# Step scheduling of a fused decoder layer: placement of the cross-attention weight loads on the sync queue, and the step offset of the Vector engine's per-sequence tasks

A Trainium2 kernel in raw Bass, reviewed for correctness before it was run.

## The reference

~~~python
import numpy as np
import jax
import jax.numpy as jnp
def _softmax(x, axis=-1):
    return jax.nn.softmax(x, axis=axis)
def _gelu(x):
    return jax.nn.gelu(x, approximate=True)
def _silu(x):
    return jax.nn.silu(x)
def _sigmoid(x):
    return jax.nn.sigmoid(x)
def _layernorm(x, axis=-1, eps=1e-05):
    m = jnp.mean(x, axis=axis, keepdims=True)
    v = jnp.var(x, axis=axis, keepdims=True)
    return (x - m) / jnp.sqrt(v + eps)
def _scatter_add(tgt, idx, src, axis=0):
    return tgt.at[idx].add(src)
def _segment_sum(src, seg, n):
    return jax.ops.segment_sum(src, seg, n)
kernel_name = 'mk_decoder_postln_d1_seqx_r8_1d619e'
def setup_inputs(seed: int=0):
    np.random.seed(seed)
    _w = jnp.asarray
    def _rec_inputs():
        import jax
        import jax.numpy as jnp
        _rk = jax.random.key(seed)
        x = 7.22e-05 + 1 * jax.random.normal(jax.random.fold_in(_rk, 1), (4, 256, 128), jnp.float32)
        _lenS = 256 - jax.random.randint(jax.random.fold_in(_rk, 7), (4,), 0, max(1, 256 // 4) + 1, jnp.int32)
        _lenS2 = 256 - jax.random.randint(jax.random.fold_in(_rk, 8), (4,), 0, max(1, 256 // 4) + 1, jnp.int32)
        _ctx_1024P = jax.random.normal(jax.random.fold_in(_rk, 11), (4, 16, 128), jnp.float32)
        _ctx_1024c = jax.random.dirichlet(jax.random.fold_in(_rk, 511), 0.3 * jnp.ones((16,), jnp.float32), (4, 256))
        _ctx_1024t = jnp.einsum('bsk,bkd->bsd', _ctx_1024c, _ctx_1024P)
        _ctx_1024t = _ctx_1024t * jax.lax.rsqrt(jnp.mean(jnp.square(_ctx_1024t)) + 1e-12) * 0.953939
        ctx_1024 = 4.13588e-05 + 0.999923 * (_ctx_1024t + 0.3 * jax.random.normal(jax.random.fold_in(_rk, 611), (4, 256, 128), jnp.float32))
        return (x, ctx_1024)
    x, ctx_1024 = _rec_inputs()
    def _L0_attn_setup():
        import jax, jax.numpy as jnp
        import numpy as np
        B, S, D = (2, 256, 128)
        H = 16
        HD = D // H
        WINDOW = 128
        SCALE = HD ** (-0.5)
        def _local_mask(seq_len):
            idx = jnp.arange(seq_len)
            band = jnp.abs(idx[:, None] - idx[None, :]) <= WINDOW // 2
            return jnp.where(band, 0.0, -jnp.inf).astype(jnp.float32)
        key = jax.random.key(seed)
        ks = jax.random.split(key, 5)
        x = jax.random.normal(ks[0], (B, S, D), dtype=jnp.float32)
        w_qkv = jax.random.normal(ks[1], (D, 3 * D), dtype=jnp.float32) * D ** (-0.5)
        b_qkv = jax.random.normal(ks[2], (3 * D,), dtype=jnp.float32) * 0.02
        w_out = jax.random.normal(ks[3], (D, D), dtype=jnp.float32) * D ** (-0.5)
        b_out = jax.random.normal(ks[4], (D,), dtype=jnp.float32) * 0.02
        return {'x': x, 'w_qkv': w_qkv, 'b_qkv': b_qkv, 'w_out': w_out, 'b_out': b_out}
    _L0_attn_all = _L0_attn_setup()
    _L0_attn_in = {k: v for k, v in _L0_attn_all.items() if k in ('w_qkv', 'b_qkv', 'w_out', 'b_out')}
    del _L0_attn_all
    def _L0_xattn_setup():
        import jax, jax.numpy as jnp
        import numpy as np
        D_MODEL = 128
        NUM_HEADS = 16
        HEAD_DIM = D_MODEL // NUM_HEADS
        MAX_SEQ = 64
        def rope_tables(seq_len, dim):
            inv_freq = 1.0 / 10000.0 ** (jnp.arange(0, dim, 2, dtype=jnp.float32) / dim)
            t = jnp.arange(seq_len, dtype=jnp.float32)
            freqs = jnp.einsum('i,j->ij', t, inv_freq)
            emb = jnp.concatenate([freqs, freqs], axis=-1)
            return (jnp.cos(emb), jnp.sin(emb))
        def rotate_half(x):
            x1, x2 = jnp.split(x, 2, axis=-1)
            return jnp.concatenate([-x2, x1], axis=-1)
        key = jax.random.key(seed)
        ks = jax.random.split(key, 12)
        B, S, D = (16, 64, D_MODEL)
        s = 1.0 / np.sqrt(D)
        inp = {'query': jax.random.normal(ks[0], (B, S, D), jnp.float32), 'key': jax.random.normal(ks[1], (B, S, D), jnp.float32), 'value': jax.random.normal(ks[2], (B, S, D), jnp.float32), 'Wq': jax.random.normal(ks[3], (D, D), jnp.float32) * s, 'bq': jnp.zeros((D,), jnp.float32), 'Wk': jax.random.normal(ks[4], (D, D), jnp.float32) * s, 'bk': jnp.zeros((D,), jnp.float32), 'Wv': jax.random.normal(ks[5], (D, D), jnp.float32) * s, 'bv': jnp.zeros((D,), jnp.float32), 'Wo': jax.random.normal(ks[6], (D, D), jnp.float32) * s, 'bo': jnp.zeros((D,), jnp.float32)}
        return inp
    _L0_xattn_all = _L0_xattn_setup()
    _L0_xattn_in = {k: v for k, v in _L0_xattn_all.items() if k in ('Wq', 'bq', 'Wk', 'bk', 'Wv', 'bv', 'Wo', 'bo')}
    del _L0_xattn_all
    def _L0_ffn_setup():
        import jax, jax.numpy as jnp
        import numpy as np
        D_MODEL = 128
        N_EXPERTS = 16
        TOP_K = 2
        EXPERT_DIM = 128
        SHARED_DIM = 256
        B, T = (2, 128)
        key = jax.random.key(seed)
        ks = jax.random.split(key, 7)
        std = 0.02
        return {'x': jax.random.normal(ks[0], (B, T, D_MODEL), dtype=jnp.float32), 'router_w': jax.random.normal(ks[1], (N_EXPERTS, D_MODEL), dtype=jnp.float32) * std, 'gate_up_w': jax.random.normal(ks[2], (N_EXPERTS, D_MODEL, 2 * EXPERT_DIM), dtype=jnp.float32) * std, 'down_w': jax.random.normal(ks[3], (N_EXPERTS, EXPERT_DIM, D_MODEL), dtype=jnp.float32) * std, 'shared_gate_w': jax.random.normal(ks[4], (SHARED_DIM, D_MODEL), dtype=jnp.float32) * std, 'shared_up_w': jax.random.normal(ks[5], (SHARED_DIM, D_MODEL), dtype=jnp.float32) * std, 'shared_down_w': jax.random.normal(ks[6], (D_MODEL, SHARED_DIM), dtype=jnp.float32) * std}
    _L0_ffn_all = _L0_ffn_setup()
    _L0_ffn_in = {k: v for k, v in _L0_ffn_all.items() if k in ('router_w', 'gate_up_w', 'down_w', 'shared_gate_w', 'shared_up_w', 'shared_down_w')}
    del _L0_ffn_all
    return {'x': x, 'ctx_1024': ctx_1024, 'L0_attn_w_qkv': _L0_attn_in['w_qkv'], 'L0_attn_b_qkv': _L0_attn_in['b_qkv'], 'L0_attn_w_out': _L0_attn_in['w_out'], 'L0_attn_b_out': _L0_attn_in['b_out'], 'L0_xattn_Wq': _L0_xattn_in['Wq'], 'L0_xattn_bq': _L0_xattn_in['bq'], 'L0_xattn_Wk': _L0_xattn_in['Wk'], 'L0_xattn_bk': _L0_xattn_in['bk'], 'L0_xattn_Wv': _L0_xattn_in['Wv'], 'L0_xattn_bv': _L0_xattn_in['bv'], 'L0_xattn_Wo': _L0_xattn_in['Wo'], 'L0_xattn_bo': _L0_xattn_in['bo'], 'L0_ffn_router_w': _L0_ffn_in['router_w'], 'L0_ffn_gate_up_w': _L0_ffn_in['gate_up_w'], 'L0_ffn_down_w': _L0_ffn_in['down_w'], 'L0_ffn_shared_gate_w': _L0_ffn_in['shared_gate_w'], 'L0_ffn_shared_up_w': _L0_ffn_in['shared_up_w'], 'L0_ffn_shared_down_w': _L0_ffn_in['shared_down_w']}
def reference(x, ctx_1024, L0_attn_w_qkv, L0_attn_b_qkv, L0_attn_w_out, L0_attn_b_out, L0_xattn_Wq, L0_xattn_bq, L0_xattn_Wk, L0_xattn_bk, L0_xattn_Wv, L0_xattn_bv, L0_xattn_Wo, L0_xattn_bo, L0_ffn_router_w, L0_ffn_gate_up_w, L0_ffn_down_w, L0_ffn_shared_gate_w, L0_ffn_shared_up_w, L0_ffn_shared_down_w):
    import jax
    import jax.numpy as jnp
    def _L0_attn_ref(x, w_qkv, b_qkv, w_out, b_out):
        import jax, jax.numpy as jnp
        import numpy as np
        B, S, D = (2, 256, 128)
        H = 16
        HD = D // H
        WINDOW = 128
        SCALE = HD ** (-0.5)
        def _local_mask(seq_len):
            idx = jnp.arange(seq_len)
            band = jnp.abs(idx[:, None] - idx[None, :]) <= WINDOW // 2
            return jnp.where(band, 0.0, -jnp.inf).astype(jnp.float32)
        b, s, _ = x.shape
        qkv = x @ w_qkv + b_qkv
        qkv = qkv.reshape(b, s, 3, H, HD).transpose(2, 0, 3, 1, 4)
        q, k, v = (qkv[0], qkv[1], qkv[2])
        mask = _local_mask(s)
        scores = jnp.einsum('bhqd,bhkd->bhqk', q, k) * SCALE + mask
        attn = jax.nn.softmax(scores, axis=-1)
        out = jnp.einsum('bhqk,bhkd->bhqd', attn, v)
        out = out.transpose(0, 2, 1, 3).reshape(b, s, D)
        return out @ w_out + b_out
    def _L0_xattn_ref(query, key, value, Wq, bq, Wk, bk, Wv, bv, Wo, bo):
        import jax, jax.numpy as jnp
        import numpy as np
        D_MODEL = 128
        NUM_HEADS = 16
        HEAD_DIM = D_MODEL // NUM_HEADS
        MAX_SEQ = 64
        def rope_tables(seq_len, dim):
            inv_freq = 1.0 / 10000.0 ** (jnp.arange(0, dim, 2, dtype=jnp.float32) / dim)
            t = jnp.arange(seq_len, dtype=jnp.float32)
            freqs = jnp.einsum('i,j->ij', t, inv_freq)
            emb = jnp.concatenate([freqs, freqs], axis=-1)
            return (jnp.cos(emb), jnp.sin(emb))
        def rotate_half(x):
            x1, x2 = jnp.split(x, 2, axis=-1)
            return jnp.concatenate([-x2, x1], axis=-1)
        B, S, D = query.shape
        H, Hd = (NUM_HEADS, HEAD_DIM)
        scale = Hd ** (-0.5)
        def proj(x, W, b):
            y = jnp.einsum('bsd,ed->bse', x, W) + b
            return y.reshape(B, S, H, Hd).transpose(0, 2, 1, 3)
        q = proj(query, Wq, bq)
        k = proj(key, Wk, bk)
        v = proj(value, Wv, bv)
        cos, sin = rope_tables(S, Hd)
        cos = cos[None, None]
        sin = sin[None, None]
        q = q * cos + rotate_half(q) * sin
        k = k * cos + rotate_half(k) * sin
        attn = jnp.einsum('bhqd,bhkd->bhqk', q, k) * scale
        attn_w = jax.nn.softmax(attn, axis=-1)
        out = jnp.einsum('bhqk,bhkd->bhqd', attn_w, v)
        out = out.transpose(0, 2, 1, 3).reshape(B, S, D)
        out = jnp.einsum('bsd,ed->bse', out, Wo) + bo
        return out
    def _L0_ffn_ref(x, router_w, gate_up_w, down_w, shared_gate_w, shared_up_w, shared_down_w):
        import jax, jax.numpy as jnp
        import numpy as np
        D_MODEL = 128
        N_EXPERTS = 16
        TOP_K = 2
        EXPERT_DIM = 128
        SHARED_DIM = 256
        B, T = (2, 128)
        Bb, Tt, C = x.shape
        N = Bb * Tt
        E = gate_up_w.shape[0]
        logits = jnp.einsum('btc,ec->bte', x, router_w)
        top_vals, top_idx = jax.lax.top_k(logits, TOP_K)
        gates = jax.nn.sigmoid(top_vals)
        xf = x.reshape(N, C)
        sel = top_idx.reshape(N, TOP_K)
        gw = gates.reshape(N, TOP_K)
        w_full = jnp.zeros((N, E), dtype=x.dtype).at[jnp.arange(N)[:, None], sel].add(gw)
        gu = jnp.einsum('nc,ech->neh', xf, gate_up_w)
        gate, up = jnp.split(gu, 2, axis=-1)
        h = jax.nn.silu(gate) * up
        out_all = jnp.einsum('neh,ehc->nec', h, down_w)
        moe = jnp.einsum('ne,nec->nc', w_full, out_all).reshape(Bb, Tt, C)
        sg = jnp.einsum('btc,sc->bts', x, shared_gate_w)
        su = jnp.einsum('btc,sc->bts', x, shared_up_w)
        shared = jnp.einsum('bts,cs->btc', jax.nn.silu(sg) * su, shared_down_w)
        return moe + shared
    x = _layernorm(x + _L0_attn_ref(x, L0_attn_w_qkv, L0_attn_b_qkv, L0_attn_w_out, L0_attn_b_out), axis=-1)
    x = _layernorm(x + _L0_xattn_ref(x, ctx_1024, ctx_1024, L0_xattn_Wq, L0_xattn_bq, L0_xattn_Wk, L0_xattn_bk, L0_xattn_Wv, L0_xattn_bv, L0_xattn_Wo, L0_xattn_bo), axis=-1)
    x = _layernorm(x + _L0_ffn_ref(x, L0_ffn_router_w, L0_ffn_gate_up_w, L0_ffn_down_w, L0_ffn_shared_gate_w, L0_ffn_shared_up_w, L0_ffn_shared_down_w), axis=-1)
    return x
_drawn_inputs = setup_inputs
def setup_inputs(seed=0):
    import zlib
    import numpy as np
    out = dict(_drawn_inputs(seed))
    spreads = {'L0_xattn_bq': (0.0, 0.44),
     'L0_xattn_bk': (0.0, 0.8),
     'L0_xattn_bv': (0.0, 0.1),
     'L0_xattn_bo': (0.0, 0.1)}
    factors = {'L0_attn_b_qkv': 2.899,
     'L0_attn_b_out': 3.066,
     'L0_ffn_router_w': 8.0,
     'L0_ffn_gate_up_w': 8.0,
     'L0_ffn_down_w': 8.0,
     'L0_ffn_shared_gate_w': 6.973,
     'L0_ffn_shared_up_w': 6.757,
     'L0_ffn_shared_down_w': 6.748}
    for name, (base, spread) in spreads.items():
        noise = np.random.default_rng([zlib.crc32(name.encode()), seed]).standard_normal(out[name].shape)
        drawn = base * np.exp(spread * noise) if base else spread * noise
        out[name] = jnp.asarray(drawn.astype(out[name].dtype))
    for name, factor in factors.items():
        out[name] = (out[name] * factor).astype(out[name].dtype)
    return out
~~~

## The kernel before

This version passed the check below.

Parts that the change does not touch are left out, as marked.

~~~python
from contextlib import ExitStack
import numpy as np
import concourse.bass as bass
from concourse import mybir
F32 = mybir.dt.float32
F32R = mybir.dt.float32r
BF16 = mybir.dt.bfloat16
U32 = mybir.dt.uint32
ALU = mybir.AluOpType
ACT = mybir.ActivationFunctionType
AX = mybir.AxisListType
B, S, D, H, HD = 4, 256, 128, 16, 8
WINDOW = 128
HALF = WINDOW // 2
N_TOK = B * S
P = 128
NT = S // P
E, TOP_K, F = 16, 2, 128
NSH = 2
NE = E + NSH
EPS = 1e-5
SCALE = float(HD) ** -0.5
BAND = P + HALF
MASKED = -1e30
NJ = 2 * B
NPART = 3
ZERO0, NM0 = 64, 96
KS_ROWS, KT_ROWS = 96, 99
AHEAD = 23
VW = 32
CH = 512
NC = N_TOK // CH
PT_RING, W_RING = 8, 6
DOWN_LAG = 3
H_RING = DOWN_LAG + 1
GU_CH = 2 * 2 * F
MOE0 = NJ * H
LAST = MOE0 + NC * NE + 8
BQ, BK, BV, XQ, XQS, XK, XKS, XV = range(8)
WQ, WQS, WK, WKS, WV, WO = range(6)
def is_local(j):
    return j < B
def tasks_at(n):
    out = []
    for j in range(NJ):
        at = {"q": -40, "q_hi": -39, "q_mid": -38, "v": -29, "stack": -31} if is_local(j) else \
             {"v": -29, "q": -34, "q_hi": -33, "q_mid": -31, "stack": -30}
        at.update({"neg_max": H - AHEAD, "nm_turn": H - AHEAD + 3, "o_even": 10, "o_odd": 18,
                   "norm0": 20, "norm1": 22, "o_turn": 24, "proj": 26, "ln": 27, "y_turn": 29})
# ... lines 50 to 56 left out
STEPS = range(-48, LAST)
A_TASKS = [t for n in STEPS for t in tasks_at(n) if t[0] in ("q", "k", "v", "nm_turn")]
K_ORDER = [j for n in STEPS for name, j in tasks_at(n) if name == ("q" if is_local(j) else "k")]
E_TASKS = [t for n in STEPS for t in tasks_at(n) if t[0] in ("norm0", "norm1", "o_turn", "proj", "y_turn", "route",
# ... lines 61 to 63 left out
def decoder_layer(nc, t, scratch_parts, scratch_w, out):
    ctx = ExitStack()
    with ctx:
        def sb(name, shape, dt=F32):
            return ctx.enter_context(nc.sbuf_tensor(name, shape, dt))
        def sem(name):
            return ctx.enter_context(nc.semaphore(name))
        def bank(name):
            return ctx.enter_context(nc.psum_tensor(name, [P, 512], F32))
# ... lines 73 to 121 left out
        spare = q_stack[0][:, :, :].rearrange("p h s -> p (h s)").bitcast(F32).rearrange("p (a b c) -> p a b c",
                                                                                          a=2, b=2)
        silu, h_raw = spare[:, 0], spare[:, 1]
        h_w = sb("h_w", [P, H_RING, CH])
        spare = k_stack[0][:, 0:8, :].rearrange("p h s -> p (h s)").bitcast(F32).rearrange("p (a n d) -> p a n d",
                                                                                          a=2, d=D)
        z3, y3 = spare[:, 0], spare[:, 1]
        stats3, mean_var3 = sb("stats3", [P, 4, 6]), sb("mean_var3", [P, 4, 2])
        var_eps3, rstd3 = sb("var_eps3", [P, 4]), sb("rstd3", [P, 4])
        half_neg3 = sb("half_neg3", [P, 4])
        ps_s = [bank("ps_s0"), bank("ps_s1")]
        ps_t = [bank("ps_t0"), bank("ps_t1")]
        ps_o = [bank("ps_o0"), bank("ps_o1")]
        ps_a, ps_e = bank("ps_a"), bank("ps_e")
        ld_first, ld_v, ld_cross, ld_tok = sem("ld_first"), sem("ld_v"), sem("ld_cross"), sem("ld_tok")
        masks_ready = sem("masks_ready")
        ld_gu, ld_down = [sem("ld_gu0"), sem("ld_gu1")], sem("ld_down")
        rows_zero = [sem(f"rows_zero{i}") for i in range(3)]
        ones_fixed, cols_fixed = sem("ones_fixed"), sem("cols_fixed")
        res_ready = sem("res_ready")
        a_filled, e_filled = sem("a_filled"), sem("e_filled")
        roped = [sem("q_roped"), sem("k_roped")]
        full_ready = [sem("q_full_ready"), sem("k_full_ready")]
        hi_ready = [sem("q_hi"), sem("k_hi")]
        rest_ready = [sem("q_rest_ready"), sem("k_rest_ready")]
        mid_ready = [sem("q_mid_ready"), sem("k_mid_ready")]
        lo_ready = [sem("q_lo"), sem("k_lo")]
        scr_written = [sem("q_scr"), sem("k_scr")]
        stacked = [[sem(f"{x}_stacked{i}") for i in range(3)] for x in "qk"]
        v_ready = sem("v_ready")
        s_scored, max_ready = sem("s_scored"), sem("max_ready")
        nm_ready, nm_turned = sem("nm_ready"), sem("nm_turned")
        nm_stacked = [sem(f"nm_stacked{i}") for i in range(2)]
        t_scored, exp_done = sem("t_scored"), sem("exp_done")
        pv_done, o_out = sem("pv_done"), sem("o_out")
        o_norm, o_turned, z_ready = sem("o_norm"), sem("o_turned"), sem("z_ready")
        var_ready, rstd_ready, y_ready = sem("var_ready"), sem("rstd_ready"), sem("y_ready")
        yT_ready, y2_split = sem("yT_ready"), sem("y2_split")
        y1_res_ready = sem("y1_res_ready")
        logits_ready = sem("logits_ready")
        top_ready, gate_exp, w_ready, wT_ready = sem("top_ready"), sem("gate_exp"), sem("w_ready"), sem("wT_ready")
        w_scr = sem("w_scr")
        w_bc_ready = [sem(f"w_bc_ready{i}") for i in range(W_RING)]
        gu_split = sem("gu_split")
        gu_done, silu_done, h_ready, down_done = sem("gu_done"), sem("silu_done"), sem("h_ready"), sem("down_done")
        var3_ready, rstd3_ready, y3_ready = sem("var3_ready"), sem("rstd3_ready"), sem("y3_ready")
        stored = sem("stored")
        dve_step = sem("dve_step")
        pool_step = sem("pool_step")
        def tok(b):
            return slice(b * S, (b + 1) * S)
        def a_turn(name, j):
            return A_TASKS.index((name, j))
        def e_turn(name, j):
            return E_TASKS.index((name, j))
        def turn_of(side, j):
            return K_ORDER.index(j) if side else j
        def q_cols(j, kt):
            return (HALF * kt, BAND) if is_local(j) else (0, S)
        def routed(m):
            return (m // NE) * E + max(0, m % NE - NSH)
        def zero_rows(stack):
            return stack[ZERO0:96, :, :].bitcast(U32)
        block = ctx.enter_context(nc.Block())
        @block.sync
        def _(sp):
            sp.dma_start(w_attn[:, 0:2], t["w_attn"][:, 0:2]).then_inc(ld_first, 16)
            sp.dma_start(xT[:, tok(0)], t["xT"][:, tok(0)]).then_inc(ld_first, 16)
            sp.dma_start(bias[:], t["bias"]).then_inc(ld_first, 16)
            sp.dma_start(w_attn[:, 2:4], t["w_attn"][:, 2:4]).then_inc(ld_v, 16)
            sp.dma_start(xT[:, S:N_TOK], t["xT"][:, S:N_TOK]).then_inc(ld_tok, 16)
            sp.dma_start(x_tok[:], t["x"].rearrange("(n p) d -> p n d", p=P)).then_inc(ld_tok, 16)
            sp.dma_start(out_bias[:], t["out_bias"].partition_broadcast(P)).then_inc(ld_tok, 16)
            def write_parts(side, j):
                sp.wait_ge(lo_ready[side], turn_of(side, j) + 1)
                sp.wait_ge(mid_ready[side], turn_of(side, j) + 1)
                sp.dma_start(scratch_parts[j, side].rearrange("a p t -> p a t"),
                             parts[side][:, :, :]).then_inc(scr_written[side], 16)
            def read_stack(side, j):
                if j >= 3:
                    sp.wait_ge(t_scored, H * (j - 2))
                else:
                    sp.wait_ge(rows_zero[j], 1)
                sp.wait_ge(scr_written[side], 16 * (turn_of(side, j) + 1))
                src = scratch_parts[j, side].rearrange("a (d h) t -> a d (h t)", d=HD)
                dst = (q_stack, k_stack)[side][j % 3][0:NPART * NPART * HD].rearrange("p h t -> p (h t)")
                if side == 0:
                    sp.dma_start(dst, src.rearrange("a d n -> (a d) n").partition_broadcast(NPART)
                                 ).then_inc(stacked[side][j % 3], 16)
                else:
                    for b in range(NPART):
                        rows = NPART * HD
                        sp.dma_start(dst[rows * b:rows * (b + 1)], src[b].partition_broadcast(NPART)
                                     ).then_inc(stacked[side][j % 3], 16)
            for n in STEPS:
                for name, j in tasks_at(n):
                    if name == "q_mid":
                        write_parts(0, j)
                        if is_local(j):
                            write_parts(1, j)
                    if name == "k_mid":
                        write_parts(1, j)
                    if name == "stack":
                        read_stack(1, j)
                        read_stack(0, j)
                    if name == "stack" and j == 0:
                        sp.dma_start(w_cross[:], t["w_cross"]).then_inc(ld_cross, 16)
                        sp.dma_start(ctxT[:], t["ctxT"]).then_inc(ld_cross, 16)
                        sp.dma_start(cos_t[:], t["cos"]).then_inc(ld_cross, 16)
                        sp.dma_start(sin_t[:], t["sin"]).then_inc(ld_cross, 16)
                        sp.dma_start(w_down[:], t["w_down"]).then_inc(ld_down, 16)
                        sp.dma_start(w_router[:], t["w_router"]).then_inc(ld_down, 16)
                        sp.dma_start(iota[:], t["iota"]).then_inc(ld_down, 16)
                if n % 8 == 2 and 0 <= n // 8 < NE // 2:
                    k = n // 8
                    if k >= 2:
                        sp.wait_ge(gu_split, 2 * (k - 1))
                    sp.dma_start(w_gu[:, k % 2, :], t["w_gu"][:, k * GU_CH:(k + 1) * GU_CH]).then_inc(ld_gu[k % 2], 16)
                if n == MOE0:
                    sp.wait_ge(pv_done, 4 * NJ)
                if n >= MOE0:
                    for m in (range(4) if n == MOE0 else [n - MOE0 + 3]):
                        if m >= NC * NE or m % NE < NSH:
                            continue
                        r = routed(m)
                        c = m // NE
                        sp.wait_ge(w_scr, 16 * 2 * (c + 1))
                        if r >= W_RING:
                            prev = r - W_RING
                            sp.wait_ge(h_ready, (prev // E) * NE + prev % E + NSH + 1)
                        sp.dma_start(w_bc[:, r % W_RING, :],
                                     scratch_w[expert_order(m % NE), c * CH:(c + 1) * CH].partition_broadcast(P)
                                     ).then_inc(w_bc_ready[r % W_RING], 16)
                    for c in range(NC):
                        if n == MOE0 + NE * (c + 1) + DOWN_LAG + 4:
                            sp.wait_ge(y3_ready, c + 1)
                            sp.dma_start(out[c * CH:(c + 1) * CH, :].rearrange("(n p) d -> p n d", p=P),
                                         y3[:]).then_inc(stored, 16)
            sp.wait_ge(stored, 16 * NC)
        @block.tensor
        def _(pe):
            def first_scores(j, i):
                unit = H * j + i
                qt, pair = i // 8, i % 8
                k0, width = q_cols(j, qt)
                dst = ps_s[unit % 2]
                if i == 0:
                    pe.wait_ge(stacked[0][j % 3], 16 * (j // 3 + 1))
                    pe.wait_ge(stacked[1][j % 3], 16 * NPART * (j // 3 + 1))
                if unit >= 2:
                    pe.wait_ge(max_ready, unit - 1)
                if is_local(j):
                    if unit == 0:
                        pe.wait_ge(masks_ready, 3)
                    pe.matmul(dst[:, 0:2 * width],
                              ident_b[:, :],
                              band[:, qt * BAND:(qt + 1) * BAND].unsqueeze(1).to_broadcast([P, 2, BAND]),
                              start=True, stop=False, skip_group_check=True)
                for k in range(2):
                    h = 2 * pair + k
                    last = pe.matmul(dst[:, k * width:(k + 1) * width],
                                     q_stack[j % 3][0:KS_ROWS, h, qt * P:(qt + 1) * P],
                                     k_stack[j % 3][0:KS_ROWS, h, k0:k0 + width],
                                     start=not is_local(j), stop=True, skip_group_check=True)
                last.then_inc(s_scored, 1)
            def second_scores(j, h):
                unit = H * j + h
                dst = ps_t[unit % 2]
                if h == 0:
                    pe.wait_ge(nm_stacked[j % 2], 16 * (j // 2 + 1))
                    if j < 3:
                        pe.wait_ge(ones_fixed, j + 1)
                if unit >= 2:
                    pe.wait_ge(exp_done, unit - 1)
                width = q_cols(j, 0)[1]
                if is_local(j):
                    pe.matmul(dst[:, 0:NT * width], ident_b[:, :], band[:, :], start=True, stop=False,
                              skip_group_check=True)
                for kt in range(NT):
                    q0 = q_cols(j, kt)[0]
                    last = pe.matmul(dst[:, kt * width:(kt + 1) * width],
                                     k_stack[j % 3][0:KT_ROWS, h, kt * P:(kt + 1) * P],
                                     q_stack[j % 3][0:KT_ROWS, h, q0:q0 + width],
                                     start=not is_local(j), stop=True, skip_group_check=True)
                last.then_inc(t_scored, 1)
            def weigh_values(j, g):
                pe.wait_ge(exp_done, H * j + 4 * g + 4)
                if g == 0:
                    pe.wait_ge(v_ready, j + 1)
                if g % 2 == 0 and j >= 1:
                    pe.wait_ge(o_out, 2 * (j - 1) + g // 2 + 1)
                for kt in range(NT):
                    q0, width = q_cols(j, kt)
                    for c in range(4):
                        h = 4 * g + c
                        col = (g % 2) * S + q0
                        last = pe.matmul(ps_o[g // 2][32 * c:32 * c + VW, col:col + width],
                                         v_ones[j % 3][:, kt, h, :],
                                         probs[:, (H * j + h) % PT_RING, kt * width:(kt + 1) * width],
                                         start=(kt == 0), stop=(kt == NT - 1), skip_group_check=True)
                last.then_inc(pv_done, 1)
            def turn_a(name, j):
                k = a_turn(name, j)
                if k:
                    last, i = A_TASKS[k - 1]
                    if last == "q" and is_local(i):
                        pe.wait_ge(full_ready[1], turn_of(1, i) + 1)
                    elif last == "q":
                        pe.wait_ge(roped[0], i - B + 1)
                    elif last == "k":
                        pe.wait_ge(roped[1], i - B + 1)
# ... lines 333 to 336 left out
            def turn_e(name, j):
                k = e_turn(name, j)
                if k:
# ... lines 340 to 344 left out
                    elif last == "proj":
                        pe.wait_ge(z_ready, i + 1)
                    elif last == "y_turn" and is_local(i):
                        pe.wait_ge(yT_ready, i + 1)
                    elif last == "y_turn":
# ... lines 350 to 448 left out
            def down(m):
# ... lines 450 to 455 left out
                for k in range(CH // P):
                    last = pe.matmul(ps_o[c][:, k * D:(k + 1) * D], h_w[:, m % H_RING, k * P:(k + 1) * P], w_down[:, e, :],
                                     start=(m % NE == 0 and k == 0), stop=(m % NE == NE - 1),
                                     skip_group_check=True)
                last.then_inc(down_done, 1)
# ... lines 461 to 465 left out
            for n in STEPS:
# ... lines 467 to 472 left out
                k = n - 6
                if k >= 0 and k % 4 == 0 and k // 4 < 4 * NJ:
                    weigh_values(k // 16, k // 4 % 4)
                for name, j in tasks_at(n):
                    task(name, j)
                m = n - MOE0
# ... lines 479 to 483 left out
        def _(dve):
# ... lines 485 to 493 left out
            def maxima(j, i):
# ... lines 495 to 497 left out
                dve.wait_ge(s_scored, unit + 1)
                if i == 0 and j >= 2:
                    dve.wait_ge(nm_ready, j - 1)
                dve.tensor_reduce(row_max[j % 2][:, qt, 2 * pair:2 * pair + 2],
# ... lines 502 to 525 left out
            def task(name, j):
                b = j % B
                if name == "q" and not is_local(j):
                    rope_side(0, j)
                if name == "k":
                    rope_side(1, j)
                if name == "neg_max":
                    dve.wait_ge(max_ready, H * (j + 1))
                    if j >= 1:
                        dve.wait_ge(a_filled, a_turn("nm_turn", j - 1) + 1)
                    m = row_max[j % 2]
                    link(dve.tensor_scalar(nm[:, :, 0, :], m[:, :, :], -1.0, None, ALU.mult))
                    link(dve.scalar_tensor_tensor(nm_rest[:, 0], m[:, :, :], -1.0, nm[:, :, 0, :],
                                                  ALU.mult, ALU.subtract))
                    link(dve.tensor_copy(nm[:, :, 1, :], nm_rest[:, 0]))
                    dve.tensor_tensor(nm[:, :, 2, :], nm_rest[:, 0], nm[:, :, 1, :],
                                      ALU.subtract).then_inc(nm_ready, 1)
                if name in ("norm0", "norm1"):
                    qt = int(name[-1])
                    dve.wait_ge(e_filled, e_turn(name, j) + 1)
                    o = ps_e[:, :].rearrange("p (h c) -> p h c", c=VW)
                    link(dve.reciprocal(denom[:, :], o[:, :, HD]))
                    ins = dve.tensor_tensor(o_tok[:, qt, :].rearrange("p (h c) -> p h c", c=HD), o[:, :, 0:HD],
                                            denom[:, :].unsqueeze(2).to_broadcast([P, H, HD]), ALU.mult)
                    ins.then_inc(o_norm, 1)
                if name == "proj":
                    dve.wait_ge(e_filled, e_turn(name, j) + 1)
                    if is_local(j):
                        dve.wait_ge(res_ready, 1)
                        res = x_tok
                    else:
                        dve.wait_ge(y1_res_ready, b + 1)
                        res = y1_res
                    ins = dve.tensor_tensor(z[:, :, :].rearrange("p n d -> p (n d)"), ps_e[:, 0:NT * D],
                                            res[:, b * NT:(b + 1) * NT, :].rearrange("p n d -> p (n d)"), ALU.add)
                    ins.then_inc(z_ready, 1)
                    dve.wait_ge(z_ready, j + 1)
                    layer_norm_stats(z, stats, mean_var, var_eps, NT, var_ready)
                if name == "ln":
                    dve.wait_ge(rstd_ready, j + 1)
                    y = y1 if is_local(j) else y2
                    for k in range(NT):
                        last = dve.tensor_scalar(y[:, b * NT + k, :], z[:, k, :], mean_var[:, k, 0:1],
                                                 rstd[:, k:k + 1], ALU.subtract, ALU.mult)
                    last.then_inc(y_ready, 1)
                    dve.wait_ge(y_ready, j + 1)
                if name == "y_turn" and not is_local(j):
                    dve.wait_ge(yT_ready, j + 1)
                    dve.tensor_tensor(y2T_lo[:, tok(b)], ps_e[:, 0:S], y2T_hi[:, tok(b)].bitcast(F32),
                                      ALU.subtract).then_inc(y2_split, 1)
                if name == "route":
                    dve.wait_ge(e_filled, e_turn(name, j) + 1)
                    ins = dve.tensor_copy(logits[:, :, :].rearrange("p n e -> p (n e)"), ps_e[:, 0:NT * E])
                    ins.then_inc(logits_ready, 1)
                    dve.wait_ge(logits_ready, b + 1)
                    for k in range(NT):
                        last = dve.max(top[:, k, :], logits[:, k, :])
                    last.then_inc(top_ready, 1)
                    dve.wait_ge(top_ready, b + 1)
                    for k in range(NT):
                        last = dve.max_index(top_at[:, k, :], top[:, k, :], logits[:, k, :])
                    link(last)
                    link(dve.tensor_copy(top_f[:, :, :], top_at[:, :, :]))
                if name == "gates":
                    dve.wait_ge(gate_exp, b + 1)
                    link(dve.tensor_scalar(gate_s[:, :, :], gate_e[:, :, :], 1.0, None, ALU.add))
                    link(dve.reciprocal(gate_s[:, :, :], gate_s[:, :, :]))
                    for k in range(NT):
                        last = dve.tensor_scalar(pick[:, k, :], iota[:, :], top_f[:, k, 0:1], gate_s[:, k, 0:1],
                                                 ALU.is_equal, ALU.mult)
                    link(last)
                    if b >= 1:
                        dve.wait_ge(e_filled, e_turn("w_turn", j - 1) + 1)
                    for k in range(NT):
                        last = dve.tensor_scalar(w_full[:, k, :], iota[:, :], top_f[:, k, 1:2], gate_s[:, k, 1:2],
                                                 ALU.is_equal, ALU.mult)
                    link(last)
                    dve.tensor_tensor(w_full[:, :, :], w_full[:, :, :], pick[:, :, :], ALU.add).then_inc(w_ready, 1)
            def hidden(m):
                c, e = m // NE, expert_order(m % NE)
                dve.wait_ge(silu_done, m + 1)
                if m >= H_RING:
                    dve.wait_ge(down_done, m - H_RING + 1)
                dst = h_raw[:, m % 2, :] if e < E else h_w[:, m % H_RING, :]
                ins = dve.tensor_tensor(dst, silu[:, m % 2, :], ps_t[m % 2][:, :], ALU.mult)
                if e < E:
                    link(ins)
                    r = routed(m)
                    dve.wait_ge(w_bc_ready[r % W_RING], 16 * (r // W_RING + 1))
                    ins = dve.tensor_tensor(h_w[:, m % H_RING, :], h_raw[:, m % 2, :], w_bc[:, r % W_RING, :], ALU.mult)
                ins.then_inc(h_ready, 1)
            def last_norm_stats(c):
                dve.wait_ge(down_done, NE * (c + 1))
                if c:
                    dve.wait_ge(y3_ready, c)
                link(dve.tensor_tensor(z3[:, :, :].rearrange("p n d -> p (n d)"), ps_o[c][:, :],
                                       y2[:, 4 * c:4 * c + 4, :].rearrange("p n d -> p (n d)"), ALU.add))
                layer_norm_stats(z3, stats3, mean_var3, var_eps3, 4, var3_ready)
            def last_norm(c):
                dve.wait_ge(rstd3_ready, c + 1)
                if c:
                    dve.wait_ge(stored, 16 * c)
                for k in range(4):
                    last = dve.tensor_scalar(y3[:, k, :], z3[:, k, :], mean_var3[:, k, 0:1], rstd3[:, k:k + 1],
                                             ALU.subtract, ALU.mult)
                last.then_inc(y3_ready, 1)
            for n in STEPS:
                if 0 <= n + AHEAD < MOE0:
                    maxima((n + AHEAD) // H, (n + AHEAD) % H)
                for name, j in tasks_at(n):
                    task(name, j)
                m = n - MOE0
                if 0 <= m < NC * NE:
                    hidden(m)
                for c in range(NC):
                    if m == NE * (c + 1) + DOWN_LAG:
                        last_norm_stats(c)
                    if m == NE * (c + 1) + DOWN_LAG + 1:
                        last_norm(c)
        @block.scalar
        def _(act):
            def exponentials(j, h):
                unit = H * j + h
                width = NT * q_cols(j, 0)[1]
                act.wait_ge(t_scored, unit + 1)
                if unit >= PT_RING:
                    act.wait_ge(pv_done, (unit - PT_RING) // 4 + 1)
                act.activation(probs[:, unit % PT_RING, 0:width], ps_t[unit % 2][:, 0:width], ACT.Exp,
                               scale=SCALE).then_inc(exp_done, 1)
            def hi_part(side, j):
                k = turn_of(side, j)
                act.wait_ge(full_ready[side], k + 1)
                if k:
                    act.wait_ge(scr_written[side], 16 * k)
                act.activation(parts[side][:, 0, :], full[side][:, :], ACT.Copy).then_inc(hi_ready[side], 1)
            def mid_part(side, j):
                act.wait_ge(rest_ready[side], turn_of(side, j) + 1)
                act.activation(parts[side][:, 1, :], rest[side][:, :], ACT.Copy).then_inc(mid_ready[side], 1)
            def task(name, j):
                b = j % B
                if name == "q" and is_local(j):
                    act.wait_ge(a_filled, a_turn(name, j) + 1)
                    for side in (0, 1):
                        if j:
                            act.wait_ge(rest_ready[side], turn_of(side, j))
                        ins = act.activation(full[side][:, :], ps_a[:, side * S:(side + 1) * S], ACT.Identity,
                                             bias=bias[:, BQ + side:BQ + side + 1])
                        ins.then_inc(full_ready[side], 1)
                if name == "q_hi":
                    for side in ((0, 1) if is_local(j) else (0,)):
                        hi_part(side, j)
                if name == "k_hi":
                    hi_part(1, j)
                if name == "q_mid":
                    for side in ((0, 1) if is_local(j) else (0,)):
                        mid_part(side, j)
                if name == "k_mid":
                    mid_part(1, j)
                if name == "v":
                    act.wait_ge(a_filled, a_turn(name, j) + 1)
                    if j < 3:
                        act.wait_ge(cols_fixed, j + 1)
                    else:
                        act.wait_ge(pv_done, 4 * (j - 2))
                    act.activation(v_ones[j % 3][:, :, :, 0:HD],
                                   ps_a[:, 0:NT * D].rearrange("p (n h c) -> p n h c", n=NT, c=HD),
                                   ACT.Copy).then_inc(v_ready, 1)
                if name == "nm_turn":
                    act.wait_ge(a_filled, a_turn(name, j) + 1)
                    if j:
                        act.wait_ge(nm_stacked[(j - 1) % 2], 16 * ((j - 1) // 2 + 1))
                    act.activation(nm_t[:, :], ps_a[0:NPART * H, :].bitcast(BF16)[:, 0:S],
                                   ACT.Copy).then_inc(nm_turned, 1)
                    act.wait_ge(nm_turned, j + 1)
                    if j >= 3:
                        act.wait_ge(t_scored, H * (j - 2))
                    act.dma_start(q_stack[j % 3][NM0:KT_ROWS, :, :], nm_t[:, :]).then_inc(nm_stacked[j % 2], 16)
                if name in ("o_even", "o_odd"):
                    k = int(name == "o_odd")
                    act.wait_ge(pv_done, 4 * j + 2 * k + 2)
                    if j and k == 0:
                        act.wait_ge(e_filled, e_turn("norm1", j - 1) + 1)
                    act.activation(oT[:, 2 * k:2 * k + 2, :].rearrange("p g s -> p (g s)"), ps_o[k][:, :],
                                   ACT.Copy).then_inc(o_out, 1)
                if name == "o_turn":
                    act.wait_ge(e_filled, e_turn(name, j) + 1)
                    col = BV if is_local(j) else XV
                    act.activation(oT_n[:, :], ps_e[:, 0:S], ACT.Identity,
                                   bias=bias[:, col:col + 1]).then_inc(o_turned, 1)
                if name == "y_turn":
                    act.wait_ge(e_filled, e_turn(name, j) + 1)
                    if is_local(j):
                        act.activation(y1T[:, tok(b)], ps_e[:, 0:S], ACT.Copy).then_inc(yT_ready, 1)
                    else:
                        act.activation(y2T[:, tok(b)], ps_e[:, 0:S], ACT.Copy)
                        act.activation(y2T_hi[:, tok(b)], ps_e[:, 0:S], ACT.Copy).then_inc(yT_ready, 1)
                if name == "route":
                    act.wait_ge(top_ready, b + 1)
                    act.activation(gate_e[:, :, :], top[:, :, 0:TOP_K], ACT.Exp, scale=-1.0).then_inc(gate_exp, 1)
                if name == "w_turn":
                    act.wait_ge(e_filled, e_turn(name, j) + 1)
                    if b:
                        act.wait_ge(w_scr, 16 * b)
                    act.activation(wT[:, :], ps_e[0:E, 0:S], ACT.Copy).then_inc(wT_ready, 1)
                    act.wait_ge(wT_ready, b + 1)
                    act.dma_start(scratch_w[:, tok(b)], wT[:]).then_inc(w_scr, 16)
            def gate(m):
                act.wait_ge(gu_done, m + 1)
                if m == 0:
                    act.wait_ge(t_scored, NJ * H)
                if m >= 2:
                    act.wait_ge(h_ready, m - 1)
                act.activation(silu[:, m % 2, :], ps_s[m % 2][:, :], ACT.Silu).then_inc(silu_done, 1)
            for n in STEPS:
                if n == -16:
                    act.memzero(zero_rows(q_stack[2]))
                    act.memzero(zero_rows(k_stack[2])).then_inc(rows_zero[2], 1)
                if 0 <= n < MOE0:
                    exponentials(n // H, n % H)
                for name, j in tasks_at(n):
                    task(name, j)
                if 0 <= n - MOE0 < NC * NE:
                    gate(n - MOE0)
        @block.gpsimd
        def _(pool):
# ... lines 751 to 795 left out
            def task(name, j):
                b = j % B
                if name == "q" and not is_local(j):
                    sum_rope(0, j)
                if name == "k":
# ... lines 801 to 811 left out
                if name == "proj":
# ... lines 813 to 815 left out
                    pool.tensor_tensor(rstd[:, :], var_eps[:, :], half_neg[:, :], ALU.pow).then_inc(rstd_ready, 1)
                if name == "y_turn" and is_local(j):
                    pool.wait_ge(y_ready, j + 1)
                    pool.tensor_tensor(y1_res[:, b * NT:(b + 1) * NT, :], y1[:, b * NT:(b + 1) * NT, :],
# ... lines 820 to 829 left out
            for n in STEPS:
                if n in (-30, -18, -12):
                    fix_columns((-30, -18, -12).index(n))
                if n == -8:
# ... lines 834 to 837 left out
                    pool.wait_ge(pool_step, 6)
                for name, j in tasks_at(n):
                    task(name, j)
                if n >= 4 and n % 8 == 4 and n // 8 < NE // 2:
                    split_weights(n // 8)
                for c in range(NC):
# ... lines 844 to 849 left out
def _layouts(inp):
# ... lines 851 to 861 left out
    gu = np.concatenate([
        inp["L0_ffn_gate_up_w"].transpose(1, 0, 2).reshape(D, E * 2 * F),
        np.stack([inp["L0_ffn_shared_gate_w"].reshape(NSH, F, D), inp["L0_ffn_shared_up_w"].reshape(NSH, F, D)],
                 axis=1).transpose(3, 0, 1, 2).reshape(D, NSH * 2 * F)], axis=1)
    down = np.concatenate([
        inp["L0_ffn_down_w"].transpose(1, 0, 2),
        inp["L0_ffn_shared_down_w"].T.reshape(NSH, F, D).transpose(1, 0, 2)], axis=1)
    return {
        "x": c(x), "xT": c(x.T), "ctxT": c(inp["ctx_1024"].reshape(N_TOK, D).T),
        "w_attn": c(np.stack([by_dim(wqkv[:, 0]), by_dim(wqkv[:, 1]), wqkv[:, 2], inp["L0_attn_w_out"]], axis=1)),
        "w_cross": c(np.stack([by_dim(wq), swap_halves(wq), by_dim(wk), swap_halves(wk), wv, wo], axis=1)),
        "bias": c(np.stack([by_dim(bqkv[0:D]), by_dim(bqkv[D:2 * D]), bqkv[2 * D:], by_dim(bq), swap_halves(bq),
                            by_dim(bk), swap_halves(bk), bv], axis=1)),
        "out_bias": c(np.stack([inp["L0_attn_b_out"], inp["L0_xattn_bo"]])),
        "w_router": c(inp["L0_ffn_router_w"].T), "w_gu": c(gu), "w_down": c(down),
    }
def _tables():
# ... lines 879 to 881 left out
    return {
        "cos": np.repeat(np.concatenate([cos, cos]), H, axis=0),
        "sin": np.repeat(np.concatenate([-sin, sin]), H, axis=0),
        "iota": np.tile(np.arange(E, dtype=np.float32), (P, 1)),
    }
def kernel(**inputs):
# ... lines 888 to 892 left out
    t = {n: nc.dram_tensor(n + "_dram", a.shape, _mybir.dt.from_np(a.dtype), kind="ExternalInput").ap()
         for n, a in arrays.items()}
    scratch_parts = nc.dram_tensor("scratch_parts", [NJ, 2, NPART, P, S], _mybir.dt.bfloat16).ap()
    scratch_w = nc.dram_tensor("scratch_w", [E, N_TOK], _mybir.dt.float32).ap()
    out = nc.dram_tensor("out_dram", [N_TOK, D], _mybir.dt.float32, kind="ExternalOutput").ap()
# ... lines 898 to 901 left out
~~~

## The change

The kernel runs a decoder layer (local attention, cross attention, mixture of experts) as one software pipeline, in which every engine walks the same `STEPS` and semaphores tie the engines together. This version issues the cross-attention and later-stage loads after the second sequence's stack reads, so that they do not compete with the start-up transfers. It also runs the Vector engine's per-sequence tasks one step later than the other engines' tasks. Score maxima then come first, and an operand produced in the same step has time to arrive before the Vector engine needs it.

~~~diff
--- before.py
+++ after.py
@@ -223,9 +223,9 @@
                         write_parts(1, j)
                     if name == "stack":
                         read_stack(1, j)
                         read_stack(0, j)
-                    if name == "stack" and j == 0:
+                    if name == "stack" and j == 1:
                         sp.dma_start(w_cross[:], t["w_cross"]).then_inc(ld_cross, 16)
                         sp.dma_start(ctxT[:], t["ctxT"]).then_inc(ld_cross, 16)
                         sp.dma_start(cos_t[:], t["cos"]).then_inc(ld_cross, 16)
                         sp.dma_start(sin_t[:], t["sin"]).then_inc(ld_cross, 16)
@@ -631,9 +631,9 @@
                 last.then_inc(y3_ready, 1)
             for n in STEPS:
                 if 0 <= n + AHEAD < MOE0:
                     maxima((n + AHEAD) // H, (n + AHEAD) % H)
-                for name, j in tasks_at(n):
+                for name, j in tasks_at(n - 1):
                     task(name, j)
                 m = n - MOE0
                 if 0 <= m < NC * NE:
                     hidden(m)
~~~

## The check

The check is the build for the chip, then a run in the instruction-level simulator with its race detector on. The run must end, and the outputs must be finite and agree with the reference within bounds. The ways it can end:

A. it passes
B. a data race: two accesses to the same memory (SBUF, PSUM or DRAM) that nothing orders, a PSUM bank conflict among them
C. a semaphore race: a wait that different increments can meet, or an increment or clear that is not ordered with a wait and can change what the wait sees
D. deadlock or hang: instructions wait on each other for ever, whether the build finds the cycle, the simulator stops, or the run times out
E. NaN or inf turns up in an output or on the way
F. wrong values: finite, but they differ from the reference by more than the check allows
G. a read of memory that was never written or still holds another tile's data, or an access out of bounds
H. the build refuses the kernel: no space, an operand or instruction that the hardware rules do not allow, or a check of the builder such as low-precision accumulation
I. the chip stops the program with an error

## The review, before the run

**What moved.** On the Vector queue, `tasks_at(n - 1)` now follows `maxima(n + AHEAD)` and also follows `hidden(n - 1 - MOE0)`, which ended the previous trip. The order among tasks is unchanged. The danger is a maxima or a `hidden` that depends on a task now queued behind it.

**Task range.** The loop starts at -48, and the listed local tasks begin at -40. The last trip, 171, covers tasks of step 170, while by the printed offset sequence 7's `y_turn` is at 112+29 = 141. No task should be dropped.

**Maxima against `neg_max`.** `neg_max(j)` ran at step 16j-7 and now runs at 16j-6, after maxima (j+1,0) and (j+1,1). `row_max` has two buffers. `maxima(j+2, 0)` comes at 16j+9 and waits on `nm_ready`. The tensor engine's `nm_turn` is at 16j-4, so this is safe.

**ps_e chain.** `norm0`, `norm1`, `proj` and `ln` have offsets 20, 22, 26 and 27, and now run at 21, 23, 27 and 28. Their tensor-engine consumers sit at 22, 24, 29 and 29. Each producer's nominal step is strictly below its consumer's, so maxima cannot close a cycle there.

**Buffers.** `z`, `nm`, `top`, `w_full` and `o_tok` keep their task order and waits. No new memory race is visible.

**Scalar tasks against `hidden` in the expert phase (least trust).** The Scalar queue was not shifted. In one trip it runs `task(name, j)` for `tasks_at(n)` and only then `gate(n - MOE0)`.

The Scalar `route` task begins with `act.wait_ge(top_ready, b + 1)`. That semaphore is incremented by the Vector engine's `route` task, which has the same name and therefore the same nominal step r. `top_ready` rises once per cross sequence, so sequence 7 (b = 3) needs all four increments.

The offset of `route` is in omitted lines, but it can be bounded. Route 7 needs `y2T` from `y_turn`, by the printed offset at 141. Its weights are needed by the first routed expert of chunk 1, m = 18+2 = 20, at step 148. So r lies in about 141 to 148, inside the expert phase, which covers steps 128 to 163. Take r = 143:

- Scalar, step 143: `route` for sequence 7 waits for `top_ready` >= 4. `gate(15)`, the 16th `silu_done`, is queued behind it.
- Vector, step 143: tasks of step 142, then `hidden(15)`, which executes `dve.wait_ge(silu_done, m + 1)`, that is 16.
- Vector, step 144: tasks of step 143, among them `route` for sequence 7, which would give the fourth `top_ready`.

`hidden(15)` waits for `gate(15)`. `gate(15)` waits behind Scalar `route`. Scalar `route` waits for Vector `route`, which is queued behind `hidden(15)`. The cycle closes for any r in the range, because `gate(r - 128)` and `hidden(r - 128)` always exist there.

Before the change, Vector `route` preceded `hidden(r - 128)` in its own trip. The preceding `hidden(r - 129)` needed nothing on the Scalar queue later than the gate from Scalar trip r-1, so there was no cycle.

Earlier sequences do not show it. During attention, the Scalar engine runs `exponentials(n)` before its tasks. The first-score matmul for `maxima(r + 24)` needs nothing from behind the Scalar `route`. The run therefore advances far before it stops.

**Moved loads.** Counts are unchanged: `ld_cross` still reaches 64 and `ld_down` 48. The loads now sit behind `read_stack(·, 1)`, which needs sequence 1's projection at step -24. If an omitted cross `k` task came before that on the tensor queue, it would wait for `ld_cross` and form a second cycle. That offset is not visible, and the outcome would be the same.

**Numerics, shapes, dtypes.** These are untouched.

Chances: A 3%, B 1.5%, C 0.5%, D 93%, E 0.5%, F 0.5%, G 0.5%, H 0.3%, I 0.2%.
Forecast: D.

## The result

The version deadlocked.

~~~text
DeadlockException: Deadlock detected!
simulate(): machine quiescent with 7 timeline(s) still parked — deadlock:
  core 0 I-1951: parked on SemWait { wait: SyncWait { sync_type: semaphore, id: 156, ant_name: Some("logits_ready"), wait_mode: sem_ge_imm, wait_value: Some(4), wait_reg: None }, receive_overhead_ns: 12 }
  core 0 I-227: parked on SemWait { wait: SyncWait { sync_type: semaphore, id: 171, ant_name: Some("h_ready"), wait_mode: sem_ge_imm, wait_value: Some(9), wait_reg: None }, receive_overhead_ns: 0 }
  core 0 I-2969: parked on SemWait { wait: SyncWait { sync_type: semaphore, id: 170, ant_name: Some("silu_done"), wait_mode: sem_ge_imm, wait_value: Some(9), wait_reg: None }, receive_overhead_ns: 11 }
  core 0 I-3857: parked on SemWait { wait: SyncWait { sync_type: semaphore, id: 157, ant_name: Some("top_ready"), wait_mode: sem_ge_imm, wait_value: Some(4), wait_reg: None }, receive_overhead_ns: 8 }
  core 0 I-3859: parked on DeviceAcquire { device: Engine { engine: Activation, component: WAIT_STAGE }, role: OTHER, parts: DeviceParts { mask: 65535, mode: 0 } }
  core 0 I-4188: parked on SemWait { wait: SyncWait { sync_type: semaphore, id: 173, ant_name: Some("var3_ready"), wait_mode: sem_ge_imm, wait_value: Some(1), wait_reg: None }, receive_overhead_ns: 35 }
  core 0 I-4190: parked on DeviceAcquire { device: Engine { engine: Pool, component: WAIT_STAGE }, role: OTHER, parts: DeviceParts { mask: 65535, mode: 0 } }
  Core 0: ACT waits for DVE, DVE waits for ACT.
  Core 0: ACT is stuck at I-3857 (Activation, kernel.py:724): top_ready (Sem157) is 3 and must be >= 4. DVE I-2978 (Max, kernel.py:582) would add 1, but comes 6 instructions after I-2969, where DVE is stuck.
  Core 0: DVE is stuck at I-2969 (EventSemaphore, just before kernel.py:610): silu_done (Sem170) is 8 and must be >= 9. ACT I-3860 (Activation, kernel.py:738) would add 1, but comes 3 instructions after I-3857, where ACT is stuck; 27 more instructions would add to it.
  Core 0: SP is stuck at I-227 (DMACopy, kernel.py:252): h_ready (Sem171) is 8 and must be >= 9. DVE I-2973 (TensorTensor, kernel.py:615) would add 1, but comes 3 instructions after I-2969, where DVE is stuck; 27 more instructions would add to it.
  Core 0: PL is stuck at I-4188 (TensorTensor, kernel.py:848): var3_ready (Sem173) is 0 and must be >= 1. DVE I-3083 (TensorScalarPtr, kernel.py:525) would add 1, but comes 76 instructions after I-2969, where DVE is stuck; 1 more instruction would add to it.
[cut]
~~~

## The repair

A later version passed the same check. Against the failing version:

~~~diff
--- before.py
+++ after.py
@@ -626,19 +626,19 @@
                 if c:
                     dve.wait_ge(stored, 16 * c)
                 for k in range(4):
                     last = dve.tensor_scalar(y3[:, k, :], z3[:, k, :], mean_var3[:, k, 0:1], rstd3[:, k:k + 1],
                                              ALU.subtract, ALU.mult)
                 last.then_inc(y3_ready, 1)
             for n in STEPS:
                 if 0 <= n + AHEAD < MOE0:
                     maxima((n + AHEAD) // H, (n + AHEAD) % H)
-                for name, j in tasks_at(n - 1):
+                for name, j in (tasks_at(n - 1) if n <= MOE0 else []) + (tasks_at(n) if n >= MOE0 else []):
                     task(name, j)
                 m = n - MOE0
                 if 0 <= m < NC * NE:
                     hidden(m)
                 for c in range(NC):
                     if m == NE * (c + 1) + DOWN_LAG:
                         last_norm_stats(c)
                     if m == NE * (c + 1) + DOWN_LAG + 1:
                         last_norm(c)
~~~

## Why

**The lines.** The fault comes from `for name, j in tasks_at(n - 1):` on the Vector queue, together with `hidden(m)` later in the same trip. The Scalar queue kept `for name, j in tasks_at(n)` followed by `gate(n - MOE0)`. The Vector `route` task therefore fell one `hidden` behind the Scalar `route` task that waits for it.

**Placing the stop.** `MOE0 = NJ * H` is 128. The Vector engine is held because `silu_done (Sem170) is 8 and must be >= 9`. The wait `dve.wait_ge(silu_done, m + 1)` gives m = 8, so this is `hidden(8)` in Vector trip 136.

On the Scalar queue, eight `silu_done` increments mean that `gate(0)` to `gate(7)` are done. The missing one is I-3860, `gate(8)`, in trip 136. I-3857 stands between `gate(7)` and `gate(8)`, so it belongs to that trip's tasks. Its wait on `top_ready` >= 4 is `act.wait_ge(top_ready, b + 1)` with b = 3. The `route` of sequence 7 thus has nominal step 136.

**Code order.**
- Scalar, trip 136: `route` of sequence 7 (I-3857), then `gate(8)` (I-3860).
- Vector, trip 136: tasks of step 135, then `hidden(8)` (I-2969).
- Vector, trip 137: tasks of step 136, whose `route` gives the fourth `top_ready` (I-2978, six instructions after I-2969).

**Who waits for whom.** Scalar `route` waits for I-2978, which is queued behind `hidden(8)`. `hidden(8)` waits for I-3860, which is queued behind Scalar `route`. The tool states the same: "ACT waits for DVE, DVE waits for ACT."

Before the change, Vector trip 136 ran `route` and then `hidden(8)`. The preceding `hidden(7)` needed nothing on the Scalar queue later than `gate(7)` in trip 135, so this cycle did not close.

**The other parked waits.** These follow from the cycle:
- SP needs `h_ready` >= 9, which `hidden(8)` would give.
- Pool needs the first `var3_ready`, which lies further down the Vector queue.
- The wait for `logits_ready` >= 4 needs the same Vector `route`. The printed text does not name its engine.

Three increments of `top_ready` arrived. Sequences 4 to 6 therefore had their `route` before step 128, where no `hidden` stands between. A later step would have closed the same cycle.

**The repair.** The new task list runs `tasks_at(n - 1)` up to trip 128 and `tasks_at(n)` from trip 128 on. Trip 128 takes both step 127 and step 128, so no task is lost or run twice. From then on every Vector task of step n again precedes `hidden(n - MOE0)`, and `route` at 136 precedes `hidden(8)`. This removes the cycle itself, and it keeps the one-step shift for the steps before 128, where no `hidden` runs.

The other edit, `if name == "stack" and j == 1:`, is still present in the version that passed. It has nothing to do with the deadlock and starts no second one.

**Not settled.** The text is cut, so any remaining stuck lines are missing. The lines that give `route` its step are left out, so 136 rests on the counts above. Whether shifting the Scalar tasks by one step as well would also have worked was not run.

## On a chip

The same program would hang on a chip: the Trainium skill's VectorE and ScalarE queues are strict FIFO (page "TensorE: Matmul & The Clock Gate"), so neither wait could be passed over. Its page "Debugging Trainium Hangs" names unsatisfiable semaphore waits as a cause of hangs, which end in an execution timeout. No chip run is shown.

## The review in hindsight

The review was right in letter and cause. The deciding step was writing out the Scalar and Vector queues of one trip side by side, and noticing that `route` has the same name and nominal step on both while only one side had moved. It found the three links of the cycle, and also why the version before had none.

Its numbers for the place were off. It put `route` of sequence 7 in "about 141 to 148" with the lower end taken from the printed `y_turn` offset of 29, and worked with step 143 and `hidden(15)`. The semaphore counts place it at step 136, with `hidden(8)` and `gate(8)`. Lines that could alter these offsets are left out above, so no blame attaches. The conclusion held because all that the argument asks of r is that `gate(r - 128)` and `hidden(r - 128)` exist, which is true at 136.

The doubt about the moved loads as a second cycle is closed by the later run: the repaired version keeps the move and passes.

## What to carry to other kernels

When one engine's task list is shifted against the others in a shared step loop, list for each phase what stands between the old and the new place of each task in its queue. If that instruction waits on another engine, check whether that engine is itself waiting, earlier in its queue, for the shifted task. A shift can be harmless through the long first phase and close a cycle only where two phases overlap, so trace the last sequence as well as the first.
